# A change to a kernel

A Trainium2 kernel in raw Bass. Each change is traced through the code before it is run; then its result is given, and at the end why.

## The inputs

From the reference program:

~~~python
kernel_name = 'mk_decoder_preln_d1_seqx_r4_3bfc90'
~~~

The reference program's inputs, by name, type and shape:

~~~text
x: float32 [8, 256, 256]
ctx_1024: float32 [8, 256, 256]
L0_attn_in_proj_w: float32 [1160, 256]
L0_attn_conv_w: float32 [640, 4]
L0_attn_conv_b: float32 [640]
L0_attn_dt_bias: float32 [8]
L0_attn_A_log: float32 [8]
L0_attn_D: float32 [8]
L0_attn_ssm_norm_w: float32 [512]
L0_attn_out_proj_w: float32 [256, 512]
L0_attn_rms_w: float32 [256]
L0_attn_fc1_w: float32 [2048, 256]
L0_attn_fc2_w: float32 [256, 1024]
L0_xattn_igate_w: float32 [4, 768]
L0_xattn_igate_b: float32 [4]
L0_xattn_fgate_w: float32 [4, 768]
L0_xattn_fgate_b: float32 [4]
L0_xattn_out_w: float32 [256]
L0_ffn_w_gate: float32 [704, 256]
L0_ffn_w_up: float32 [704, 256]
L0_ffn_w_down: float32 [256, 704]
~~~

## The kernel

This version passes the check below. Parts that the changes do not touch are left out, as marked.

~~~python
from contextlib import ExitStack
import concourse.bass as bass
from concourse import mybir
F32 = mybir.dt.float32
I32 = mybir.dt.int32
BF16 = mybir.dt.bfloat16
ALU = mybir.AluOpType
ACT = mybir.ActivationFunctionType
AX = mybir.AxisListType
P = 128
B, S, D = 8, 256, 256
C = S // P
# ... lines 13 to 15 left out
NH, HD, NS = 8, 64, 64
CONV = 4
NCH = (DI + 2 * NS) // P
DIN = 2 * DI + 2 * NS + NH
# ... lines 20 to 46 left out
def middle(ap, n):
    return ap.unsqueeze(1).to_broadcast([ap.shape[0], n, ap.shape[1]])
# ... lines 49 to 108 left out
def build(nc, a, out):
    ctx = ExitStack()
    with ctx:
# ... lines 112 to 117 left out
        bank = [ps[:, k, :] for k in range(8)]
        m = Shared()
        m.nc, m.a, m.out, m.sb, m.plain, m.bank, m.ps = nc, a, out, sb, plain, bank, ps
# ... lines 121 to 131 left out
        m.head_c = sb("head_c", [P, 3, NH])
# ... lines 133 to 144 left out
        m.ident_h = sb("ident_h", [P, P], BF16)
        m.masked_h = sb("masked_h", [P, P], BF16)
# ... lines 147 to 149 left out
        def together(*parts):
            with ExitStack() as held, nc.Block() as m.block:
# ... lines 152 to 155 left out
        def allot_mamba(m):
            m.zs = sb("zs", [P, T, DI])
            m.xs = sb("xs", [P, T, DI])
            m.scores = sb("scores", [P, B, 3 * P])
            m.dt = sb("dt", [P, T, NH])
            m.da = sb("da", [P, T, NH])
            m.decay_to_end = sb("decay_to_end", [P, T, NH])
            m.decay_from_start = sb("decay_from_start", [P, T, NH])
# ... lines 164 to 170 left out
def softplus_finish(dve, done, exp_done, out, work, sign, before=2):
# ... lines 172 to 193 left out
class Quantiser:
    def __init__(self, dve, done, name, sb, width, lifted=None, lead=LEAD):
# ... lines 196 to 201 left out
        self.scale = sb(f"{name}_scale", [P, self.nb])
        self.inv = sb(f"{name}_inv", [P, self.nb])
    STEPS = 9
    STEPS_AWAY = 8
    def step(self, k, unit, x):
# ... lines 207 to 209 left out
        v, g, amax, scale, inv = self.v[:], self.g[:], self.amax[:], self.scale[:], self.inv[:]
        base = self.lead + (self.STEPS_AWAY if away else self.STEPS) * unit
        if away and k == 5:
            return
        if k > 0 and not (away and k == 6):
            dve.wait_ge(done, base + (k if k <= 5 or not away else k - 1))
        if k == 0:
            dve.tensor_reduce(amax, blocks(x), AX.X, ALU.max, apply_absolute_value=True).then_inc(done, 1)
        elif k == 1:
            dve.tensor_scalar(scale, amax, 1.0 / 6.0, 1e-12, ALU.mult, ALU.max).then_inc(done, 1)
        elif k == 2:
            dve.reciprocal(inv, scale).then_inc(done, 1)
# ... lines 222 to 233 left out
        else:
            dve.scalar_tensor_tensor(blocks(x), blocks(v), -1.0, inner(scale, QB), ALU.mult, ALU.mult).then_inc(done, 1)
def masks(pool, m, filled, selected):
# ... lines 237 to 240 left out
    pool.memset(m.ident_h[:], 0.0)
    pool.memset(m.masked_h[:], 0.0)
# ... lines 243 to 245 left out
    def diagonal(t):
        return pool.affine_select(out=t, in_=t, pattern=[[-1, P]], compare_op=ALU.not_equal, fill=1.0,
                                  base=0, channel_multiplier=1)
    def not_after(t, fill):
        return pool.affine_select(out=t, in_=t, pattern=[[1, P]], compare_op=ALU.is_ge, fill=fill,
                                  base=0, channel_multiplier=-1)
    diagonal(m.ident[:]).then_inc(selected, 1)
    diagonal(m.ident_h[:])
    not_after(m.le[:], 0.0)
    not_after(m.masked_h[:], MASKED)
    pool.affine_select(out=m.gt[:], in_=m.gt[:], pattern=[[-1, P]], compare_op=ALU.is_gt, fill=0.0,
                       base=0, channel_multiplier=1).then_inc(selected, 1)
# ... lines 258 to 260 left out
def on(stage, unit, *args, n=B):
    if 0 <= unit < n:
        stage(unit, *args)
def front(m):
    nc, sb, bank = m.nc, m.sb, m.bank
    SCAN, MLP = 9, 18
    STEPS = MLP + B + 3
    PAD = CONV - 1
    TAPPED = 6
    ORDER = [4, 0, 1, 2, 3]
    PAIRS = KM // 2
    flat = lambda t: t.rearrange("p t h -> p (t h)")
    heads = lambda ap: ap.rearrange("p (h c) -> p h c", h=NH)
    heads4 = lambda ap: ap.rearrange("p (h c) -> p h c", h=4)
    fold = sb("fold", [P, 4880])
    over_fold = carver(fold)
    conv = over_fold("conv", [P, 2, NCH, S])
    w_in = over_fold("w_in", [P, KD, DIN])
    e_own = sb("e_own", [P, NH * P])
    over_fold = carver(fold)
    e_conv = over_fold("e_conv", [P, NH * P])
    over_fold("conv_0_end", [P, NCH * S - NH * P])
    xn = over_fold("xn", [P, C, D])
    junk2 = over_fold("junk2", [P, D // 2]).bitcast(BF16)
    over_fold("conv_1_end", [P, NCH * S - C * D - D // 2])
    e_w_in = over_fold("e_w_in", [P, C, NH * P])
    E = [[e_conv, e_own[:]], [e_w_in[:, 0, :], e_w_in[:, 1, :]]]
    xpad_all = sb("xpad", [P, 2 * NCH * (PAD + S)])
    xpad = xpad_all[:].rearrange("p (r k t) -> p r k t", r=2, k=NCH)
    dtx = carver(xpad_all)("dtx", [P, 2, C, DI])
    xF_all = sb("xF", [P, 2 * 4 * S])
    xF = xF_all[:].rearrange("p (r k t) -> p r k t", r=2, k=4)
    over_xF = carver(xF_all)
    edtx = over_xF("edtx", [P, 2, DI])
    ygT = over_xF("ygT", [P, C, DI])
    bc = sb("bc", [P, C * DI])
    bF = bc[0:NS, 0:2 * S].rearrange("p (r t) -> p r t", r=2)
    cF = bc[0:NS, 2 * S:4 * S].rearrange("p (r t) -> p r t", r=2)
    dx = bc[:].rearrange("p (c e) -> p c e", c=C)
    st = sb("ln_st", [P, B, C, 6])
    mv = sb("ln_mv", [P, B, C, 2])
    ve = sb("ln_ve", [P, B, C])
    rstd = sb("ln_rstd", [P, B, C])
    neg_a = sb("neg_a", [P, NH])
    ms = sb("ms", [P, B, C])
    rs = sb("rs", [P, B, C])
    ms2 = sb("ms2", [P, B, C])
    rs2 = sb("rs2", [P, B, C])
    q_st = sb("q_st", [P, B, C, 6])
    q_mv = sb("q_mv", [P, B, C, 2])
    q_ve = sb("q_ve", [P, B, C])
    q_rstd = sb("q_rstd", [P, B, C])
    W = T * NH
    segs = sb("segs", [P, 2048])
    over_segs = carver(segs)
    work = [over_segs(f"sp{k}", [P, W]) for k in range(5)]
    raw = over_segs("dt_raw", [P, W])
    ones = over_segs("ones", [P, P])
    both = over_segs("cs", [P, 2, P])
    rest = over_segs("cs_rest", [P, 2, P])
    pieces = over_segs("cs_pieces", [P, 3 * P]).bitcast(BF16).rearrange("p (g k t) -> p g k t", g=2, k=3)
    rows_dram = nc.dram_tensor("segment_rows", (W, 6, P), BF16).ap()
    stationary = segs[:, 0:1024].bitcast(BF16).rearrange("p (r e) -> p r e", r=2)
    moving = segs[:, 1024:2048].bitcast(BF16).rearrange("p (r e) -> p r e", r=2)
    FLOOR, ON_GRID = -200.0, 1.5 * 2.0 ** 15
    ROWS_IN = 4 * 16
    over_z = carver(m.zs[:].rearrange("p t e -> p (t e)"))
    over_x = carver(m.xs[:].rearrange("p t e -> p (t e)"))
    w_fc2 = over_z("w_fc2", [P, KM, D])
    m.ffn_w = over_z("ffn_w", [P, FFN_W])
    gate = over_x("gate", [P, 2, 2 * S])
    hid = over_x("hid", [P, 2, KM, S])
    q = over_x("q", [P, C, D])
    kT = over_x("kT", [P, 2, KD, S])
    UNIT = FFN_W // B
    s = m.plain(
# ... lines 337 to 343 stand in the diff
    x_in = [m.plain(f"x_in{b}")[f"x_in{b}"] for b in range(B)]
    rows_in = [m.plain(f"rows_in{r}")[f"rows_in{r}"] for r in range(2)]
    g = m.plain(
        "wq_step x_u k_in0 k_in1 fc1_ps gate_ready hid_ready fc2_ps x1_ready q_stats q_mv_ready q_ve_ready "
        "q_rstd_ready q_ready qT_ps qT_ready gates_ps gates_saved ffn_w_in fc2_in")
    k_in = (g["k_in0"], g["k_in1"])
    wq = Quantiser(nc.vector, g["wq_step"], "wq", over_z, UNIT, lead=0)
    TAPS = [(m.conv_w, "conv_w"), (m.conv_b, "conv_b"), (m.head_c, "head_c")]
    LATER = [(m.norm_w, "norm_w"), (m.rms_w, "rms_w"), (m.w_out, "w_out"), (m.gate_w, "gate_w"),
             (m.gate_b, "gate_b"), (m.out_w, "out_w"), (m.w_fc1, "w_fc1")]
    block = m.block
    @block.sync
    def _(sp):
        src = m.a["x"].rearrange("(t p) d -> p t d", p=P)
        for b in range(B):
            here = slice(C * b, C * (b + 1))
            sp.dma_start(m.x_res[:, here, :], src[:, here, :]).then_inc(x_in[b], 16)
            if b == 1:
                for kk in range(KD):
                    sp.dma_start(w_in[:, kk, :], m.a["w_in"][:, kk, :]).then_inc(s["w_in_in"], 16)
        for dst, name in LATER:
            sp.dma_start(dst[:], m.a[name]).then_inc(s["later_in"], 16)
        for phase in COUNTS:
            raise_counts(sp, m, phase)
        sp.wait_ge(s["pieces_ready"], 1)
        sp.dma_start(rows_dram, pieces.rearrange("p g k t -> p (g k) t")).then_inc(s["seg_stored"], 16)
        sp.wait_ge(s["segs_set"], 1)
        for n in range(T):
            r = n % 2
            after(sp, s["seg_ps"], 2 * (n - 1))
            for half in range(2):
                src = rows_dram[n * NH:(n + 1) * NH, 3 * half:3 * half + 3, :].rearrange("h k t -> k h t")
                to = 6 * half
                sp.dma_start(moving[to:to + 3, r, :].rearrange("k (h t) -> k h t", h=NH), src)\
                  .then_inc(rows_in[r], 16)
                sp.dma_start(stationary[to + 3:to + 6, r, :].rearrange("k (h t) -> k h t", h=NH), src)\
                  .then_inc(rows_in[r], 16)
        sp.wait_ge(s["ygT_ps"], T)
        sp.wait_ge(s["ms_ready"], T)
        sp.dma_start(w_fc2, m.a["w_fc2"]).then_inc(g["fc2_in"], 16)
        sp.dma_start(m.ffn_w, m.a["ffn_w"]).then_inc(g["ffn_w_in"], 16)
        for b in range(B):
            after(sp, g["gates_ps"], b - 1)
            sp.dma_start(kT[:, b % 2, :, :], m.a["ctxT"][:, :, b * S:(b + 1) * S]).then_inc(k_in[b % 2], 16)
    @block.gpsimd
    def _(pool):
        pool.memset(ones, 1.0)
        masks(pool, m, s["filled"], s["selected"])
        def rstds(b):
            pool.wait_ge(s["ln_mv"], b + 1)
            pool.tensor_scalar(ve[:, b, :], mv[:, b, :, 1], LN_EPS, None, ALU.add).then_inc(s["ln_ve"], 1)
            pool.wait_ge(s["ln_ve"], b + 1)
            pool.tensor_tensor(rstd[:, b, :], ve[:, b, :], m.minus_half[:, 0:C], ALU.pow).then_inc(s["ln_rstd"], 1)
        def sum_weights():
# ... lines 398 to 403 stand in the diff
                pool.wait_ge(s["xs_saved"], n + 1)
                pool.wait_ge(s["g_ps"], B)
                after(pool, s["yg_ready"], n - 1)
                pool.tensor_tensor(heads(dx[:, c, :]), heads(m.xs[:, n, :]), inner(m.head_c[:, 2, :], HD), ALU.mult)\
                    .then_inc(s["dx_ready"], 1)
        def norm_gate(b):
            pool.wait_ge(s["ms_ready"], C * (b + 1))
            pool.tensor_scalar(ms[:, b, :], ms[:, b, :], 1.0 / DI, LN_EPS, ALU.mult, ALU.add).then_inc(s["ms_mean"], 1)
            pool.wait_ge(s["ms_mean"], b + 1)
            pool.tensor_tensor(rs[:, b, :], ms[:, b, :], m.minus_half[:, 0:C], ALU.pow).then_inc(s["rs_ready"], 1)
        def norm_sum(b):
            pool.wait_ge(s["ms2_ready"], C * (b + 1))
            pool.tensor_scalar(ms2[:, b, :], ms2[:, b, :], 1.0 / D, LN_EPS, ALU.mult, ALU.add)\
                .then_inc(s["ms2_mean"], 1)
            pool.wait_ge(s["ms2_mean"], b + 1)
            pool.tensor_tensor(rs2[:, b, :], ms2[:, b, :], m.minus_half[:, 0:C], ALU.pow).then_inc(s["rs2_ready"], 1)
        def q_rstds(b):
            pool.wait_ge(g["q_mv_ready"], b + 1)
            pool.tensor_scalar(q_ve[:, b, :], q_mv[:, b, :, 1], LN_EPS, None, ALU.add).then_inc(g["q_ve_ready"], 1)
            pool.wait_ge(g["q_ve_ready"], b + 1)
            pool.tensor_tensor(q_rstd[:, b, :], q_ve[:, b, :], m.minus_half[:, 0:C], ALU.pow)\
                .then_inc(g["q_rstd_ready"], 1)
        def add_mamba(b):
            pool.wait_ge(s["u2_ready"], b + 1)
            here = slice(C * b, C * (b + 1))
            pool.tensor_tensor(m.x_res[:, here, :], m.x_res[:, here, :], m.u_res[:, here, :], ALU.add)\
                .then_inc(g["x_u"], 1)
        for k in range(STEPS):
            on(rstds, 2 * k)
# ... lines 433 to 438 stand in the diff
            on(add_mamba, k - MLP)
            on(q_rstds, k - MLP - 1)
    @block.tensor
    def _(pe):
        def turn_u(b):
            pe.wait_ge(s["u_ready"], b + 1)
            after(pe, s["uT_ready"], b)
            for kk in range(KD):
                for c in range(C):
                    last = pe.transpose(bank[0][:, kk * S + c * P:kk * S + (c + 1) * P],
                                        m.u_res[:, C * b + c, kk * P:(kk + 1) * P], m.ident[:])
            last.then_inc(s["u_ps"], 1)
        def turned_u(b, kk):
            return m.xnT[:, b, kk * S:(kk + 1) * S]
        def time_steps(j):
            pe.wait_ge(s["w_in_in"], 16 * KD)
            pe.wait_ge(s["uT_ready"], 2 * j + 2)
            for n in range(4 * j, 4 * j + 4):
                for kk in range(KD):
                    last = pe.matmul(bank[7][:, n * NH:(n + 1) * NH],
                                     turned_u(n // C, kk)[:, (n % C) * P:(n % C + 1) * P],
                                     w_in[:, kk, DIN - NH:DIN], start=(kk == 0), stop=(kk == KD - 1))
            last.then_inc(s["dt_ps"], 1)
        def sum_steps():
            pe.wait_ge(s["da_ready"], 1)
            pe.wait_ge(s["selected"], 2)
            pe.matmul(bank[7][:, P:2 * P], m.gt[:], flat(m.da[:]), start=True, stop=True)
            pe.matmul(bank[7][:, 2 * P:3 * P], m.le[:], flat(m.da[:]), start=True, stop=True)
            pe.transpose(bank[7][:, 3 * P:4 * P], flat(m.da[:]), m.ident[:]).then_inc(s["da_ps"], 1)
        def channels(b, tiles):
            pe.wait_ge(s["w_in_in"], 16 * KD)
            pe.wait_ge(s["uT_ready"], b + 1)
            for k in tiles:
                n, ch = NCH * b + k, ORDER[k]
                after(pe, s["xpad_ready"], n - 1)
                w0 = DI + ch * P
                for kk in range(KD):
                    last = pe.matmul(bank[1 + n % 2][:, 0:S], w_in[:, kk, w0:w0 + P], turned_u(b, kk),
                                     start=(kk == 0), stop=(kk == KD - 1))
                last.then_inc(s["xbc_ps"], 1)
        def rows(b, c):
            after(pe, s["z_saved"], C * b + c - 1)
            for kk in range(KD):
                last = pe.matmul(bank[3 + c][:], turned_u(b, kk)[:, c * P:(c + 1) * P], w_in[:, kk, 0:DI],
                                 start=(kk == 0), stop=(kk == KD - 1))
            last.then_inc(s["z_ps"], 1)
        def score(b):
            pe.wait_ge(s["silu_ready"], NCH * b + 1)
            after(pe, s["g_saved"], b)
            p = b % 2
            pe.matmul(bank[6][:, 0:S], bF[:, p, 0:P], cF[:, p, :], start=True, stop=True)
            pe.matmul(bank[6][:, S:S + P], bF[:, p, P:S], cF[:, p, P:S], start=True,
                      stop=True).then_inc(s["g_ps"], 1)
        def turn_x(b, c):
            pe.wait_ge(s["silu_ready"], NCH * b + NCH)
            after(pe, s["xs_saved"], C * b + c)
            for k in range(DI // P):
                last = pe.transpose(bank[5][:, k * P:(k + 1) * P], xF[:, b % 2, k, c * P:(c + 1) * P], m.ident[:])
            last.then_inc(s["xsT_ps"], 1)
        def decays(b, c):
            n = C * b + c
            r = n % 2
            pe.wait_ge(rows_in[r], ROWS_IN * (n // 2 + 1))
            pe.wait_ge(s["xpad_ready"], NCH * B)
# ... lines 503 to 514 stand in the diff
            pe.wait_ge(s["m_ready"], n + 1)
            pe.wait_ge(s["dtx_ready"], b + 1)
            if c == 1:
                pe.wait_ge(s["z_saved"], T)
            after(pe, s["y_sum"], n - 1)
            for h in range(NH):
                last = pe.matmul(bank[2 + c][:, h * HD:(h + 1) * HD], E[p][c][:, h * P:(h + 1) * P],
                                 dtx[:, p, c, h * HD:(h + 1) * HD], start=True, stop=True)
            if c == 1:
                pe.wait_ge(s["edtx_ready"], b + 1)
                after(pe, s["off_ready"], b)
                last = pe.matmul(bank[4][:], m.scores[:, b, P:2 * P], edtx[:, p, :], start=True, stop=True)
            last.then_inc(s["y_ps"], 1)
        def turn(b, c):
            n = C * b + c
            pe.wait_ge(s["yg_ready"], n + 1)
            pe.wait_ge(s["xs_saved"], T)
            after(pe, s["ygT_ready"], n)
            for k in range(DI // P):
                last = pe.transpose(bank[5][:, k * P:(k + 1) * P], m.zs[:, n, k * P:(k + 1) * P], m.ident[:])
            last.then_inc(s["ygT_ps"], 1)
        def project_out(b, c):
            pe.wait_ge(s["weights_scaled"], 1)
            pe.wait_ge(s["g_saved"], B)
            pe.wait_ge(s["ygT_ready"], C * b + c + 1)
            after(pe, s["u2_ready"], b)
            for k in range(DI // P):
                last = pe.matmul(bank[6][:, c * D:(c + 1) * D], ygT[:, c, k * P:(k + 1) * P], m.w_out[:, k, :],
                                 start=(k == 0), stop=(k == DI // P - 1))
            last.then_inc(s["o_ps"], 1)
        def turn_xn(b):
            pe.wait_ge(s["xn_ready"], b + 1)
            pe.wait_ge(s["decays_kept"], 1)
            after(pe, s["xnT_ready"], b)
            for kk in range(KD):
                for c in range(C):
                    last = pe.transpose(bank[7][:, kk * S + c * P:kk * S + (c + 1) * P],
                                        xn[:, c, kk * P:(kk + 1) * P], m.ident[:])
            last.then_inc(s["xnT_ps"], 1)
        def fc1(b, pair):
            n, r = PAIRS * b + pair, pair % 2
            pe.wait_ge(s["xnT_ready"], b + 1)
            pe.wait_ge(s["later_in"], 16 * len(LATER))
            pe.wait_ge(s["seg_read"], 2 * T)
            pe.wait_ge(s["y_sum"], T - 1 + r)
            after(pe, g["hid_ready"], n - 1)
            for half, base in ((0, 0), (2, HM)):
                for i in range(2):
                    col = base + (2 * pair + i) * P
                    for kk in range(KD):
                        last = pe.matmul(bank[half + r][:, i * S:(i + 1) * S], m.w_fc1[:, kk, col:col + P],
                                         m.xnT[:, b, kk * S:(kk + 1) * S], start=(kk == 0), stop=(kk == KD - 1))
            last.then_inc(g["fc1_ps"], 1)
        def fc2(b):
            p = b % 2
            pe.wait_ge(g["fc2_in"], 16)
            pe.wait_ge(s["off_ready"], B)
            pe.wait_ge(s["ygT_ready"], T)
            pe.wait_ge(g["hid_ready"], PAIRS * (b + 1))
            after(pe, g["x1_ready"], C * b)
            for c in range(C):
                for k in range(KM):
                    last = pe.matmul(bank[4 + c][:, 0:D], hid[:, p, k, c * P:(c + 1) * P], w_fc2[:, k, :],
                                     start=(k == 0), stop=(k == KM - 1))
                last.then_inc(g["fc2_ps"], 1)
        def turn_q(b):
            pe.wait_ge(g["q_ready"], b + 1)
            pe.wait_ge(s["u2_ready"], B)
            after(pe, g["qT_ready"], b)
            for k in range(KD):
                for c in range(C):
                    last = pe.transpose(bank[6][:, k * S + c * P:k * S + (c + 1) * P], q[:, c, k * P:(k + 1) * P],
                                        m.ident[:])
            last.then_inc(g["qT_ps"], 1)
        def gates(b):
            p = b % 2
            pe.wait_ge(g["qT_ready"], b + 1)
# ... lines 592 to 631 left out
            on(fc1, k - MLP, 1)
            on(turn, b - 2, 0)
            on(decays, b, 0)
            on(mix, b - 1, 0)
            on(turn, b - 2, 1)
            on(project_out, b - 2, 0)
            on(decays, b, 1)
            on(mix, b - 1, 1)
            on(project_out, b - 2, 1)
            on(turn_xn, b - 5)
            on(fc1, k - MLP, 2)
            on(fc1, k - MLP, 3)
            on(fc2, k - MLP - 1)
            on(turn_q, k - MLP - 2)
            on(gates, k - MLP - 3)
    @block.scalar
    def _(act):
        for dst, name in TAPS:
            act.dma_start(dst[:], m.a[name]).then_inc(s["taps_in"], 16)
        act.wait_ge(s["taps_in"], 16 * len(TAPS))
        act.activation(neg_a[:], m.head_c[:, 1, :], ACT.Exp).then_inc(s["sp_exp"], 1)
        act.wait_ge(s["pads_clear"], 1)
        def turned(b):
            act.wait_ge(s["u_ps"], b + 1)
            act.activation(m.xnT[:, b, :], bank[0][:], ACT.Copy).then_inc(s["uT_ready"], 1)
        def step_exp():
            act.wait_ge(s["sp_dve"], 1)
            act.activation(work[1], work[0], ACT.Exp, scale=-1.0).then_inc(s["sp_act"], 1)
        def pad(b, k):
            n = NCH * b + k
            act.wait_ge(s["xbc_ps"], n + 1)
            after(act, s["conv_ready"], NCH * (b - 1))
            act.activation(xpad[:, b % 2, k, PAD:], bank[1 + n % 2][:, 0:S], ACT.Copy).then_inc(s["xpad_ready"], 1)
        def first_tap(b, k):
            n, ch = NCH * b + k, ORDER[k]
            act.wait_ge(s["xpad_ready"], n + 1)
            act.wait_ge(s["silu_ready"], NCH * (b - 1))
            act.activation(conv[:, b % 2, k, :], xpad[:, b % 2, k, 0:S], ACT.Copy, scale=m.conv_w[:, ch, 0:1])\
               .then_inc(s["tap_ready"], 1)
        def silu(b, k):
            p, ch = b % 2, ORDER[k]
            act.wait_ge(s["conv_ready"], NCH * b + k + 1)
            if k == 0:
                after(act, s["g_ps"], b - 1)
                act.activation(bF[:, p, :], conv[0:NS, p, k, :], ACT.Silu, bias=m.conv_b[0:NS, ch:ch + 1])
                act.activation(cF[:, p, :], conv[NS:P, p, k, :], ACT.Silu,
                               bias=m.conv_b[NS:P, ch:ch + 1]).then_inc(s["silu_ready"], 1)
            else:
                if k == 1:
                    after(act, s["xsT_ps"], C * (b - 1))
                act.activation(xF[:, p, ch, :], conv[:, p, k, :], ACT.Silu,
                               bias=m.conv_b[:, ch:ch + 1]).then_inc(s["silu_ready"], 1)
        def scale_weights():
            act.wait_ge(s["later_in"], 16 * len(LATER))
            for k in range(DI // P):
                last = act.activation(m.w_out[:, k, :], m.w_out[:, k, :], ACT.Copy, scale=m.norm_w[:, k:k + 1])
            last.then_inc(s["weights_scaled"], 1)
        def save_scores(b):
            act.wait_ge(s["g_ps"], b + 1)
            act.activation(m.scores[:, b, :], bank[6][:, 0:3 * P], ACT.Copy).then_inc(s["g_saved"], 1)
        def silu_z(b, c):
            act.wait_ge(s["z_ps"], C * b + c + 1)
            act.activation(m.zs[:, C * b + c, :], bank[3 + c][:], ACT.Silu).then_inc(s["z_saved"], 1)
        def save_x(b, c):
            act.wait_ge(s["xsT_ps"], C * b + c + 1)
            act.activation(m.xs[:, C * b + c, :], bank[5][:], ACT.Copy).then_inc(s["xs_saved"], 1)
        def ends():
            act.wait_ge(s["da_ps"], 1)
            act.wait_ge(s["pieces_ready"], 1)
            act.activation(flat(m.decay_to_end[:]), bank[7][:, P:2 * P], ACT.Exp)
            act.activation(flat(m.decay_from_start[:]), bank[7][:, 2 * P:3 * P], ACT.Exp)\
               .then_inc(s["decays_kept"], 1)
        def exps(b, c):
            n = C * b + c
            if b == 1:
                act.wait_ge(s["z_ps"], T)
            after(act, s["y_ps"], n - 3)
            for half in range(2):
                act.wait_ge(s["seg_ps"], 2 * n + half + 1)
                act.activation(E[b % 2][c][:, 512 * half:512 * (half + 1)], bank[half][:], ACT.Exp)\
                   .then_inc(s["seg_read"], 1)
        def squares(b, c):
            n = C * b + c
            act.wait_ge(s["yg_ready"], n + 1)
            act.wait_ge(s["xsT_ps"], T)
            after(act, s["o_ps"], n - 1)
            act.activation(ygT[:, c, :], m.zs[:, n, :], ACT.Square, accum_out=ms[:, b, c:c + 1])\
               .then_inc(s["ms_ready"], 1)
        def turned_y(b, c):
            n = C * b + c
            act.wait_ge(s["ygT_ps"], n + 1)
            act.wait_ge(s["ms_ready"], n + 1)
            act.activation(ygT[:, c, :], bank[5][:], ACT.Copy).then_inc(s["ygT_ready"], 1)
        def squares2(b):
            act.wait_ge(s["u2_ready"], b + 1)
            for c in range(C):
                n = C * b + c
                after(act, s["ms2_ready"], n)
                act.activation(junk2, m.u_res[:, n, :], ACT.Square,
                               accum_out=ms2[:, b, c:c + 1]).then_inc(s["ms2_ready"], 1)
        def normed(b):
            act.wait_ge(s["rs2_ready"], b + 1)
            after(act, s["xnT_ps"], b)
            for c in range(C):
                last = act.activation(xn[:, c, :], m.u_res[:, C * b + c, :], ACT.Copy, scale=rs2[:, b, c:c + 1])
            last.then_inc(s["xn_ready"], 1)
        def turned_xn(b):
            act.wait_ge(s["xnT_ps"], b + 1)
            for kk in range(KD):
                cols = slice(kk * S, (kk + 1) * S)
                last = act.activation(m.xnT[:, b, cols], bank[7][:, cols], ACT.Copy, scale=m.rms_w[:, kk:kk + 1])
            last.then_inc(s["xnT_ready"], 1)
        def silu_gate(b, pair):
            n, r = PAIRS * b + pair, pair % 2
            act.wait_ge(s["yg_ready"], T)
            act.wait_ge(g["fc1_ps"], n + 1)
            after(act, g["hid_ready"], n - 1)
            act.activation(gate[:, r, :], bank[2 + r][:], ACT.Silu).then_inc(g["gate_ready"], 1)
        def turned_q(b):
            act.wait_ge(g["qT_ps"], b + 1)
            act.activation(m.xnT[:, b, :], bank[6][:], ACT.Copy).then_inc(g["qT_ready"], 1)
        for k in range(STEPS):
            b = k - SCAN
            if k == 6:
                step_exp()
            on(turned_xn, b - 6)
            for i in range(3):
                on(pad, k - 2, i)
                on(first_tap, k - 2 if k - 2 >= TAPPED else B, i)
                on(silu, k - 3, i)
            on(turned, 2 * k - 2)
            on(silu_z, k - 3, 0)
            for i in range(3, NCH):
                on(pad, k - 2, i)
                on(first_tap, k - 2 if k - 2 >= TAPPED else B, i)
                on(silu, k - 3, i)
            on(save_scores, k - 3)
            on(turned, 2 * k - 1)
            on(save_x, k - 3, 0)
            if k == 4:
                scale_weights()
            on(silu_z, k - 3, 1)
            on(save_x, k - 3, 1)
            if b == 0:
                ends()
            on(silu_gate, k - MLP, 0)
            on(silu_gate, k - MLP, 1)
            on(squares, b - 2, 0)
            on(turned_y, b - 2, 0)
            on(exps, b, 0)
            on(squares, b - 2, 1)
            on(turned_y, b - 2, 1)
            on(exps, b, 1)
            on(squares2, b - 4)
            on(normed, b - 5)
            on(silu_gate, k - MLP, 2)
            on(silu_gate, k - MLP, 3)
            on(turned_q, k - MLP - 2)
    @block.vector
    def _(dve):
# ... lines 792 to 811 left out
            for tap in range(CONV):
                for k in tiles:
                    n, ch = NCH * b + k, ORDER[k]
                    if tap == 0 and b >= TAPPED:
                        dve.wait_ge(s["xpad_ready"], n + 1)
                        dve.wait_ge(s["tap_ready"], n + 1 - NCH * TAPPED)
                        continue
                    if tap == 0:
                        dve.wait_ge(s["xpad_ready"], n + 1)
                        dve.tensor_scalar(conv[:, p, k, :], xpad[:, p, k, 0:S], m.conv_w[:, ch, 0:1], None,
                                          ALU.mult).then_inc(s["conv_step"], 1)
                        continue
                    if b < TAPPED:
                        before = PAD * (NCH * b + tiles[0]) + len(tiles) * (tap - 1) + (k - tiles[0]) + 1
                    else:
                        before = (PAD * NCH * TAPPED + (PAD - 1) * (NCH * (b - TAPPED) + tiles[0])
                                  + len(tiles) * (tap - 2) + (k - tiles[0]) + 1)
                    if b < TAPPED or tap > 1:
                        dve.wait_ge(s["conv_step"], before)
                    dve.scalar_tensor_tensor(conv[:, p, k, :], xpad[:, p, k, tap:tap + S],
                                             m.conv_w[:, ch, tap:tap + 1], conv[:, p, k, :], ALU.mult, ALU.add)\
                       .then_inc(s["conv_step"] if tap < PAD else s["conv_ready"], 1)
        def soft_start():
            dve.wait_ge(s["dt_ps"], 4)
            dve.tensor_tensor(raw.rearrange("p (t h) -> p t h", h=NH),
                              bank[7][:, 0:W].rearrange("p (t h) -> p t h", h=NH),
                              middle(m.head_c[:, 0, :], T), ALU.add).then_inc(s["cs_step"], 1)
            dve.wait_ge(s["cs_step"], 1)
            softplus_start(dve, s["sp_dve"], raw, work, 1.0)
        def soft_rest():
            n = softplus_finish(dve, s["sp_dve"], s["sp_act"], flat(m.dt[:]), work, 1.0)
            dve.wait_ge(s["sp_exp"], 1)
            dve.tensor_scalar(neg_a[:], neg_a[:], -1.0, None, ALU.mult).then_inc(s["sp_dve"], 1)
            dve.wait_ge(s["sp_dve"], n + 1)
            dve.tensor_tensor(m.da[:], m.dt[:], middle(neg_a[:], T), ALU.mult).then_inc(s["da_ready"], 1)
        def pieces_of_sums():
            at = 1
            def step(ins):
                nonlocal at
                at += 1
                ins.then_inc(s["cs_step"], 1)
                dve.wait_ge(s["cs_step"], at)
            turned = bank[7][:, 3 * P:4 * P]
            shifted, grid, below = work[0], work[1], work[2]
            dve.wait_ge(s["da_ps"], 1)
            dve.wait_ge(s["filled"], 1)
            step(dve.tensor_scalar(shifted, turned, FLOOR, ON_GRID, ALU.max, ALU.add))
            step(dve.tensor_scalar(grid, shifted, ON_GRID, None, ALU.subtract))
            step(dve.scalar_tensor_tensor(below, turned, FLOOR, grid, ALU.max, ALU.subtract))
            dve.tensor_tensor_scan(both[:, 0, :], ones, grid, 0.0, ALU.mult, ALU.add)
            step(dve.tensor_tensor_scan(both[:, 1, :], ones, below, 0.0, ALU.mult, ALU.add))
            step(dve.tensor_copy(pieces[:, :, 0, :], both))
            step(dve.tensor_tensor(rest, both, pieces[:, :, 0, :], ALU.subtract))
            step(dve.tensor_copy(pieces[:, :, 1, :], rest))
            step(dve.tensor_tensor(rest, rest, pieces[:, :, 1, :], ALU.subtract))
            dve.tensor_copy(pieces[:, :, 2, :], rest).then_inc(s["pieces_ready"], 1)
        def set_segs():
            dve.wait_ge(s["seg_stored"], 16)
            dve.memset(stationary, 0.0)
            dve.memset(moving, -1.0).then_inc(s["segs_kept"], 1)
            dve.wait_ge(s["segs_kept"], 1)
            dve.memset(stationary[0:12, :, :], 1.0).then_inc(s["segs_set"], 1)
        def inputs(b):
            p = b % 2
            dve.wait_ge(s["xs_saved"], C * (b + 1))
            dve.wait_ge(s["xsT_ps"], C * (B - 1))
            dve.wait_ge(s["conv_ready"], NCH * B)
            after(dve, s["y_ps"], C * (b - 1))
            for c in range(C):
                last = dve.tensor_tensor(heads(dtx[:, p, c, :]), heads(m.xs[:, C * b + c, :]),
                                         inner(m.dt[:, C * b + c, :], HD), ALU.mult)
            last.then_inc(s["dtx_ready"], 1)
            dve.wait_ge(s["dtx_ready"], b + 1)
            dve.wait_ge(s["decays_kept"], 1)
            after(dve, s["yg_ready"], C * (b - 1))
            dve.tensor_tensor(heads(edtx[:, p, :]), heads(dtx[:, p, 0, :]),
                              inner(m.decay_to_end[:, C * b, :], HD), ALU.mult).then_inc(s["edtx_ready"], 1)
# ... lines 889 to 898 stand in the diff
            dve.wait_ge(s["dx_ready"], n + 1)
            y = dx[:, c, :]
            if c == 1:
                carried = edtx[:, p, :]
                dve.tensor_tensor(heads(carried), heads(bank[4][:]), inner(m.decay_from_start[:, n, :], HD), ALU.mult)\
                   .then_inc(s["off_ready"], 1)
                dve.wait_ge(s["off_ready"], b + 1)
                dve.tensor_tensor(y, y, carried, ALU.add).then_inc(s["y_off"], 1)
                dve.wait_ge(s["y_off"], b + 1)
            dve.tensor_tensor(y, bank[2 + c][:], y, ALU.add).then_inc(s["y_sum"], 1)
            dve.wait_ge(s["y_sum"], n + 1)
            dve.wait_ge(s["z_saved"], n + 1)
            dve.tensor_tensor(m.zs[:, n, :], y, m.zs[:, n, :], ALU.mult).then_inc(s["yg_ready"], 1)
        def sums(b):
            dve.wait_ge(s["rs_ready"], b + 1)
            dve.wait_ge(s["o_ps"], C * (b + 1))
            for c in range(C):
                here = m.u_res[:, C * b + c, :]
                last = dve.scalar_tensor_tensor(here, bank[6][:, c * D:(c + 1) * D], rs[:, b, c:c + 1], here,
                                                ALU.mult, ALU.add)
            last.then_inc(s["u2_ready"], 1)
        def hidden(b, pair):
            p, n, r = b % 2, PAIRS * b + pair, pair % 2
            dve.wait_ge(g["gate_ready"], n + 1)
            if pair == 0:
                after(dve, g["fc2_ps"], C * (b - 1))
            dve.tensor_tensor(hid[:, p, 2 * pair:2 * pair + 2, :].rearrange("p k t -> p (k t)"), bank[r][:],
                              gate[:, r, :], ALU.mult).then_inc(g["hid_ready"], 1)
        def residual(b):
            dve.wait_ge(g["x_u"], b + 1)
            for c in range(C):
                n = C * b + c
                dve.wait_ge(g["fc2_ps"], n + 1)
                dve.tensor_tensor(m.x_res[:, n, :], m.x_res[:, n, :], bank[4 + c][:, 0:D], ALU.add)\
                   .then_inc(g["x1_ready"], 1)
            dve.wait_ge(g["x1_ready"], C * (b + 1))
            for c in range(C):
                last = dve.bn_stats(q_st[:, b, c, :], m.x_res[:, C * b + c, :])
            last.then_inc(g["q_stats"], 1)
            dve.wait_ge(g["q_stats"], b + 1)
            for c in range(C):
                last = dve.bn_aggr(q_mv[:, b, c, :], q_st[:, b, c, :])
            last.then_inc(g["q_mv_ready"], 1)
        def gate_rows(b):
            dve.wait_ge(g["gates_ps"], b + 1)
            dve.tensor_tensor(m.graw[:, C * b:C * (b + 1), :],
                              bank[7][:, 0:C * 2 * XH].rearrange("p (c g) -> p c g", c=C),
                              middle(m.gate_b[:], C), ALU.add).then_inc(g["gates_saved"], 1)
        def norm(b):
            dve.wait_ge(g["q_rstd_ready"], b + 1)
            after(dve, g["qT_ps"], b)
            for c in range(C):
                last = dve.tensor_scalar(q[:, c, :], m.x_res[:, C * b + c, :], q_mv[:, b, c, 0:1],
                                         q_rstd[:, b, c:c + 1], ALU.subtract, ALU.mult)
            last.then_inc(g["q_ready"], 1)
        def quantise(b, first, end):
            if first == 0:
                dve.wait_ge(g["ffn_w_in"], 16)
                after(dve, g["wq_step"], Quantiser.STEPS * b)
            for k in range(first, end):
                wq.step(k, b, m.ffn_w[:, b * UNIT:(b + 1) * UNIT])
        for k in range(STEPS):
            b = k - SCAN
            on(sums, b - 3)
            if k == 6:
                soft_start()
            on(apply, 2 * k - 2)
            on(apply, 2 * k - 1)
            on(convolve, k - 2, [0, 1])
            if k == 6:
                soft_rest()
            if k == 8:
                set_segs()
            on(convolve, k - 2, [2, 3])
            if k == 7:
                pieces_of_sums()
# ... lines 975 to 993 left out
def gates(m):
    nc, sb, bank = m.nc, m.sb, m.bank
# ... lines 996 to 1022 left out
    block = m.block
    @block.gpsimd
# ... lines 1025 to 1028 left out
    @block.vector
# ... lines 1030 to 1063 left out
    @block.scalar
    def _(act):
        act.wait_ge(s["gt_dve"], 2)
        act.activation(work[1][:], work[0][:], ACT.Exp, scale=-1.0).then_inc(s["gt_act"], 1)
# ... lines 1068 to 1074 left out
        act.activation(nm[:], nm[:], ACT.Exp, scale=-1.0).then_inc(s["gt_act"], 1)
# ... lines 1076 to 1079 left out
    @block.tensor
# ... lines 1081 to 1104 left out
def mixer_and_ffn(m):
    nc, sb, bank, ps = m.nc, m.sb, m.bank, m.ps
    rmax = sb("rmax", [P, 2, XH * S], BF16)
    over_x = carver(m.xs[:].rearrange("p t e -> p (t e)"))
    over_s = carver(m.scores[:].rearrange("p b e -> p (b e)"))
# ... lines 1110 to 1145 left out
    block = m.block
    @block.sync
# ... lines 1148 to 1181 left out
    @block.tensor
    def _(pe):
        def args(b, p):
# ... lines 1185 to 1189 left out
            for par in range(2):
                pe.matmul(bank[par][:].rearrange("p (k t) -> p k t", k=2), m.minus_one[:], r[:, par], start=True,
                          stop=False, skip_group_check=True)
                last = pe.matmul(bank[par][:].rearrange("p (k t) -> p k t", k=2)[:, :, 0:P], m.ident_h[:],
                                 middle(m.masked_h[:], 2), start=False, stop=True, skip_group_check=True)
            last.then_inc(s["arg0_ps"], 1)
            pe.wait_ge(s["w1_exp"], LEAD + b)
            for par in range(2):
                pe.matmul(bank[2][:, par * S:(par + 1) * S].rearrange("p (k t) -> p k t", k=2), m.minus_one[:],
                          r[:, par, :, P:S], start=(par == 0), stop=False, skip_group_check=True)
            pe.matmul(bank[2][:].rearrange("p (h t) -> p h t", h=XH), m.ident_h[:], middle(m.masked_h[:], XH),
                      start=False, stop=True, skip_group_check=True).then_inc(s["arg1_ps"], 1)
        def scores(b, p, c, par):
# ... lines 1203 to 1209 left out
        def scores0(b, p):
            pe.wait_ge(s["w_ready"], LEAD + C * (b - 1) + 1)
            scores(b, p, 0, 0)
            scores(b, p, 0, 1).then_inc(s["qk_ps"], 1)
        def scores1_even(b, p):
# ... lines 1215 to 1217 left out
            scores(b, p, 1, 0).then_inc(s["half_ps"], 1)
        def scores1_odd(b, p):
            pe.wait_ge(s["half_ps"], LEAD + b + 1)
            scores(b, p, 1, 1).then_inc(s["qk_ps"], 1)
# ... lines 1222 to 1270 left out
    @block.scalar
    def _(act):
        def exps(b, p):
            act.wait_ge(m.gates_done, 1)
            for c, (w, src_ps, done) in enumerate(((w0, s["arg0_ps"], s["w0_exp"]), (w1, s["arg1_ps"], s["w1_exp"]))):
# ... lines 1276 to 1279 left out
                for i in range(XH):
# ... lines 1281 to 1283 left out
                    last = act.activation(w[:, p, i, :], src, ACT.Exp,
# ... lines 1285 to 1306 left out
        def lift_h(t, p):
            act.wait_ge(f["hq_step"], LEAD + Quantiser.STEPS_AWAY * t + 5)
            act.activation(hq.g[:], hq.g[:], ACT.Relu, bias=m.grid_bias[:], scale=GRID).then_inc(f["h_lifted"], 1)
        def lift_x(t, p):
            act.wait_ge(f["xq_step"], LEAD + Quantiser.STEPS_AWAY * t + 5)
            act.activation(xq.g[:], xq.g[:], ACT.Relu, bias=m.grid_bias[:], scale=GRID).then_inc(f["x_lifted"], 1)
        def norm(t, p):
            act.wait_ge(f["f_shift_ready"], LEAD + t + 1)
            act.wait_ge(f["xT_ps"], LEAD + t - 1)
            act.activation(xf[:, p, :], row(m.x_res, t), ACT.Identity, bias=shift[:, p, :], scale=rstd[:, p, :])\
# ... lines 1317 to 1320 left out
    @block.vector
    def _(dve):
# ... lines 1323 to 1332 left out
        def normalise(b, p):
# ... lines 1334 to 1338 left out
            STEPS = 5
            base = LEAD + STEPS * b
            dve.tensor_scalar(d, sums[:, :, :, XD], -1.0, None, ALU.mult).then_inc(s["post"], 1)
            dve.wait_ge(s["post"], base + 1)
            dve.tensor_tensor(d, sums[:, :, :, XD], d, ALU.max).then_inc(s["post"], 1)
            dve.wait_ge(s["post"], base + 2)
            nm = m.nm_tok[:].rearrange("p (c r) -> p c r", c=C)[:, :, bass.ds(b * XH, XH)]
            dve.scalar_tensor_tensor(d, d, 1e-8, nm, ALU.add, ALU.max).then_inc(s["post"], 1)
            dve.wait_ge(s["post"], base + 3)
            dve.reciprocal(den[:, p, :], den[:, p, :]).then_inc(s["post"], 1)
            dve.wait_ge(s["post"], base + 4)
# ... lines 1350 to 1356 left out
            dve.wait_ge(s["post"], base + 5)
# ... lines 1358 to 1362 left out
        def scale(b, p):
# ... lines 1364 to 1398 left out
        last = [stage for k in range(6, 9) for stage in ((step_x(k), 1), (step_h(k), 3))]
        mixer = [(lambda b, p: weights(b, p, 0), 1), (lambda b, p: weights(b, p, 1), 1), (variance, 3),
                 (normalise, 2), (scale, 3)]
        forward = [(product, 3), *first, (tile_stats, 0), (output, 5), (tile_mean, 0), *last]
        pipelines(dve, B, mixer, T, forward, BEGIN, OVERLAP)
    @block.gpsimd
    def _(pool):
# ... lines 1406 to 1412 left out
        def residual(b, p):
            pool.wait_ge(s["hn_ready"], LEAD + b + 1)
            rows = h[:, p, :, :].rearrange("p (c h) e -> p c (h e)", c=C)
            pool.tensor_tensor(rows, rows, middle(m.out_w[:], C), ALU.mult).then_inc(s["hn_scaled"], 1)
# ... lines 1417 to 1479 left out
~~~

## The check

Each version is built for the chip and then run in the instruction-level simulator with its race detector on. The run must end, and the outputs must be finite and agree with the reference within bounds. A version can fail by a data race, a semaphore race, a deadlock, NaN or inf, wrong values, a read of memory that it has not written, or a refusal by the build. The simulator fills memory that was never written with NaN and refuses most reads of bytes that still belong to an earlier tile.

## Change 1, to the kernel above

~~~diff
--- before.py
+++ after.py
@@ -337,7 +337,7 @@
         "tap_ready filled selected pads_clear w_in_in taps_in later_in "
         "ln_stats ln_mv ln_ve ln_rstd u_ready u_ps uT_ready dt_ps sp_dve sp_act sp_exp da_ready da_ps cs_step "
         "pieces_ready segs_kept segs_set seg_stored decays_kept xbc_ps xpad_ready conv_step conv_ready silu_ready "
-        "xsT_ps xs_saved z_ps z_saved g_ps g_saved "
+        "xsT_ps xs_saved z_ps z_saved g_ps g_saved g_masked "
         "seg_ps seg_read m_ready dtx_ready edtx_ready y_ps dx_ready off_ready y_off y_sum yg_ready ms_ready ms_mean "
         "rs_ready ygT_ps ygT_ready o_ps u2_ready ms2_ready ms2_mean rs2_ready xn_ready xnT_ps xnT_ready "
         "weights_scaled weights_summed")
@@ -398,6 +398,13 @@
             pool.wait_ge(s["later_in"], 16 * len(LATER))
             pool.tensor_tensor(m.gate_kv[:], m.gate_w[:, KD:2 * KD, :], m.gate_w[:, 2 * KD:, :], ALU.add)\
                 .then_inc(s["weights_summed"], 1)
+        def mask_scores(b):
+            pool.wait_ge(s["g_saved"], b + 1)
+            for block in (0, 2):
+                tile = m.scores[:, b, block * P:(block + 1) * P]
+                last = pool.affine_select(out=tile, in_=tile, pattern=[[1, P]], compare_op=ALU.is_ge, fill=0.0,
+                                          base=0, channel_multiplier=-1)
+            last.then_inc(s["g_masked"], 1)
         def skips(b):
             for c in range(C):
                 n = C * b + c
@@ -433,6 +440,7 @@
             on(rstds, 2 * k + 1)
             if k == 4:
                 sum_weights()
+            on(mask_scores, k - 3)
             on(skips, k - SCAN - 1)
             on(norm_gate, k - SCAN - 2)
             on(norm_sum, k - SCAN - 4)
@@ -503,12 +511,10 @@
             pe.wait_ge(s["selected"], 2)
             for half in range(2):
                 after(pe, s["seg_read"], 2 * n + half - 1)
-                pe.matmul(heads4(bank[half]), m.ident_h[:], middle(m.masked_h[:], 4), start=True, stop=False,
-                          skip_group_check=True)
                 for h in range(4):
                     cols = slice((4 * half + h) * P, (4 * half + h + 1) * P)
                     last = pe.matmul(bank[half][:, h * P:(h + 1) * P], stationary[:, r, cols], moving[:, r, cols],
-                                     start=False, stop=(h == 3), skip_group_check=True)
+                                     start=True, stop=True)
                 last.then_inc(s["seg_ps"], 1)
         def mix(b, c):
             n, p = C * b + c, b % 2
@@ -889,10 +895,10 @@
         def weights(b, c):
             n = C * b + c
             dve.wait_ge(s["seg_read"], 2 * (n + 1))
-            dve.wait_ge(s["g_saved"], b + 1)
-            mask = m.scores[:, b, 0:P] if c == 0 else m.scores[:, b, 2 * P:3 * P]
+            dve.wait_ge(s["g_masked"], b + 1)
+            kept = m.scores[:, b, 0:P] if c == 0 else m.scores[:, b, 2 * P:3 * P]
             e = heads(E[b % 2][c])
-            dve.tensor_tensor(e, e, middle(mask, NH), ALU.mult).then_inc(s["m_ready"], 1)
+            dve.scalar_tensor_tensor(e, e, 1.0, middle(kept, NH), ALU.min, ALU.mult).then_inc(s["m_ready"], 1)
         def outputs(b, c):
             n, p = C * b + c, b % 2
             dve.wait_ge(s["y_ps"], n + 1)
~~~

### Trace

1. The hunks in order.
 - Semaphore list: adds `g_masked`.
 - Pool: adds `mask_scores(b)`, which does two in-place `affine_select` on `m.scores[:, b, 0:P]` and `[2P:3P]`.
 - Pool loop: calls it with unit `k - 3`, after `sum_weights` and before `skips`.
 - PE `decays`: drops the `ident_h` x `masked_h` matmul into banks 0 and 1. The four per-head matmuls become `start=True, stop=True`.
 - DVE `weights`: waits on `g_masked` instead of `g_saved`, and computes min(e, 1.0) * scores.

2. Semaphores. The printed part of the `s` list holds 63 names, now 64. Adding 8 `x_in`, 2 `rows_in` and 20 in `g` gives 94, and the core has 256. Lists of the other phases are partly left out, and one more name leaves ample room on what is printed. `g_masked` rises once per b, 1 to 8, from Pool alone. Its only waiter asks for b+1.

3. Is the mask the right way round? `score` writes `bF[:, p, 0:P]` (source s on partitions) against `cF` (target t in columns). Block 0 is therefore first half on first half, block 1 is first half on second half, and block 2 is second on second. The select keeps t - s >= 0 and fills 0.0 elsewhere. `not_after(m.masked_h[:], MASKED)` used the same pattern, base and multiplier. Block 1 needs no mask and gets none. `for block in (0, 2)` is local to `mask_scores`, so the outer `block` that carries the decorators is untouched.

4. Who writes the scores before the select? `save_scores(b)` writes all 3P columns and raises `g_saved` to b+1 on that ACTIVATE. Pool waits for `g_saved` b+1. For b=0 this is 1, for b=4 it is 5, for b=7 it is 8. The writer never returns to the same b, so nothing overwrites the masked tile in this phase.

5. Does `last.then_inc` cover both selects? Only block 2's select carries the increment. The Trainium skill's GPSIMD page says each Q7 core takes its share of N+1 after finishing its share of N, and an instruction completes only when all eight cores are done. Every core has therefore finished block 0's share by then. The two selects touch disjoint columns and each reads only its own bytes. No core reads partitions that another core wrote in the preceding Pool instruction. The neighbours (`rstds`, `sum_weights`, `skips`) touch other buffers.

6. Readers of the masked tile. `weights(b, c)` waits `g_masked` b+1 before reading block 0 or 2. PE in `mix(b, 1)` reads `m.scores[:, b, P:2 * P]`, which Pool does not write. That read waits `m_ready` n+1, which follows `g_masked`, which follows `g_saved`. The ordering from ACT's write to PE's read survives the moved wait.

7. Can the new Pool wait form a cycle? `mask_scores(0)` stands at Pool k=3, after `rstds(6)` and `rstds(7)`, so all `rstds` work is issued before the first new wait. `mask_scores(7)` stands at k=10, ahead of `skips(0)`.
 - `skips(0)` already waits `g_ps` 8. It now effectively needs `g_saved` 8 too.
 - ACT reaches `save_scores(7)` at k=10, before `exps(1, 0)`. Up to there ACT has issued only `exps(0, 0)` and `exps(0, 1)`, with y_ps targets -3 and -2. `squares(b - 2)` is still out of range.
 - ACT's silu(7) needs `conv_ready` from DVE k=9 and `g_ps` from `score`. Neither needs `dx_ready`, which outputs for unit 0 consume.
 - PE `mix(0, 0)` needs m_ready 1, so g_masked 1, available from Pool k=3. `mix(0, 1)` waits z_saved 16, which ACT reaches after `save_scores(7)`.
 The exact places of `score` in the PE loop and of `inputs`, `weights` and `outputs` in the DVE loop are left out. The old `g_ps` >= B wait already tied `skips(0)` to the last score, and no printed edge leads from `save_scores(7)` back to `skips(0)`.

8. `decays` after the removal. The first matmul used to clear bits over the bank and the four heads accumulated onto it. Each head now writes 128 disjoint columns with `start=True`. The skill's PSUM page says such a start clears bits over the whole 2 KiB bank but not data, so head 0's finished result survives heads 1 to 3. Nothing accumulates afterwards. Four heads of 128 fp32 fill the bank exactly, so `exps` reads only written words.

9. Bank reuse. `after(pe, s["seg_read"], 2 * n + half - 1)` for n=1, half=0 asks 1, which is ACT's read of bank 0 for n=0. For n=15, half=1 it asks 30, which is bank 1 for n=14. The removed matmul carried no wait of its own, and `selected` 2 is still waited. The mixer still uses `masked_h` and `ident_h`.

10. The values. An argument is cs[t] - cs[s] over decay sums of non-positive da. For t >= s it is at most about zero, so E <= 1 up to rounding, and the min changes nothing material. For t < s it is positive, and MASKED no longer holds it down.
 Can Exp overflow? The sum spans up to 127 steps, each floored at -200, so the bound is far above 88, where fp32 Exp reaches inf. Whether the drawn inputs get there depends on `head_c` and dt, which are not printed. With inf the DVE computes min(inf, 1) = 1, then 1 * 0.0 = 0, because the select wrote an exact 0.0. No NaN arises, since the arguments stay finite. The output keeps the reference value. What remains is an inf briefly held in E. The stated condition is that outputs be finite, though an inf on the way is also a listed fault.

11. The DVE instruction. `scalar_tensor_tensor(e, e, 1.0, middle(kept, NH), ALU.min, ALU.mult)` gives (e min 1.0) * kept. Both inputs are fp32 in SBUF. `e` is [P, 8, 128], and `middle` broadcasts [P, 128] to [P, 8, 128]. `kept` starts at partition 0, as does E, so the skill's hang rule for differing start quadrants is not met. The in-place form equals the old one. ACT's write of E is ordered by `seg_read` 2(n+1): 2 for n=0, 32 for n=15. PE reads only after `m_ready`.

12. Weighing. Ordering, PSUM bits, mask direction and operands all close. The riskiest new access is DVE's read of the in-place masked scores, closed by `dve.wait_ge(s["g_masked"], b + 1)`. The remaining doubt is a transient inf from the unmasked Exp, which the min and the exact zero remove before any sum. If the simulator objects to it, E is the first fault. The forecast is a pass, with that reservation.

Verdict before the run: it passes the check (chance of passing: 64 in 100).

### Result

The version produced NaN or inf.

~~~text
NonfiniteError: dt.float32@ps_set:[[4096, 128], [1, 512]]_acted has 8128 nonfinite elements, 12.40234375%
~~~

## Trying a fix

Step 10's overflow: `exps` writes inf into E. The 8128 nonfinite elements equal 128 * 127 / 2, likely one head's whole t < s triangle, in the 512-column bank. The repair must bound the argument before Exp; doing so inside ACT adds no cross-engine wait.

~~~diff
--- before.py
+++ after.py
@@ -339,5 +339,5 @@
         "pieces_ready segs_kept segs_set seg_stored decays_kept xbc_ps xpad_ready conv_step conv_ready silu_ready "
         "xsT_ps xs_saved z_ps z_saved g_ps g_saved g_masked "
-        "seg_ps seg_read m_ready dtx_ready edtx_ready y_ps dx_ready off_ready y_off y_sum yg_ready ms_ready ms_mean "
+        "seg_ps seg_flat seg_read m_ready dtx_ready edtx_ready y_ps dx_ready off_ready y_off y_sum yg_ready ms_ready ms_mean "
         "rs_ready ygT_ps ygT_ready o_ps u2_ready ms2_ready ms2_mean rs2_ready xn_ready xnT_ps xnT_ready "
         "weights_scaled weights_summed")
@@ -715,6 +715,8 @@
             for half in range(2):
                 act.wait_ge(s["seg_ps"], 2 * n + half + 1)
-                act.activation(E[b % 2][c][:, 512 * half:512 * (half + 1)], bank[half][:], ACT.Exp)\
-                   .then_inc(s["seg_read"], 1)
+                e = E[b % 2][c][:, 512 * half:512 * (half + 1)]
+                act.activation(e, bank[half][:], ACT.Relu, scale=-1.0).then_inc(s["seg_flat"], 1)
+                act.wait_ge(s["seg_flat"], 2 * n + half + 1)
+                act.activation(e, e, ACT.Exp, scale=-1.0).then_inc(s["seg_read"], 1)
         def squares(b, c):
             n = C * b + c
~~~

Relu of the negated argument is never negative, so Exp of its negation lies in [0, 1]. Kept entries retain exp(arg), and masked ones become 1 before the zeroed scores remove them. `seg_flat` rises once per half on ACT, to 32, and orders Exp after Relu. One more semaphore fits what is printed. `seg_read` still follows the last bank read. The main risk is a second fault in the left-out loops that the NaN check hid. Chance of passing: 87 in 100.

The patched version passed the check.

The run confirms that bounding the argument inside `exps` clears the message; the patched version was not run on a chip. It cures the fault: no inf is made, Pool's mask stays, and the matmul stays dropped. It costs a second ACTIVATE per half, and PE gets each bank back only after Exp, though Relu is its last reader. `ALU.min` in `weights` is now redundant; that was not tested alone.

## Why change 1 failed

The check lists NaN or inf as a fault of its own, and the message shows that it is applied to an intermediate activation result, so a bound placed after Exp comes too late. Before the change, the matmul of `m.ident_h[:]` by `middle(m.masked_h[:], 4)` added `MASKED` where t < s and so kept those arguments down.

On a chip (not run), min(inf, 1.0) is 1, times the selected 0.0 is 0, so by the code's arithmetic only the checker objects.

The trace in hindsight. Step 10 found the overflow and then let it go: "The output keeps the reference value." It noted that inf on the way is a listed fault, but rated it by its effect on the output, and step 12 did the same. The forecast let the final values decide, although the check lists NaN or inf apart from wrong values and does not limit it to outputs.

The printed code gave strong evidence. `FLOOR` of -200.0 allows one step to exceed 88, and nothing between the per-head matmul and `ACT.Exp` bounded the argument any longer. The min against 1.0 itself shows that positive arguments were expected. The drawn decay sizes and the value of `MASKED` stay unprinted.

Steps 3, 8 and 9, on the mask direction, the PSUM starts and the bank reuse, hold, and the patched version rests on them.

To carry over. When a change moves a mask from before Exp to after it, and the unmasked argument can exceed about 88, bound the Exp argument at the masked positions. A later min or multiply by zero does not satisfy a checker that rejects inf in an intermediate result.
